# A change to a kernel

A Trainium2 kernel in raw Bass. Each change is traced through the code before it is run; then its result is given, and at the end why.

## The inputs

From the reference program:

~~~python
kernel_name = 'mk_flamingo_gated_d2_seqx_r4_5f97be'
~~~

The reference program's inputs, by name, type and shape:

~~~text
x: float32 [1, 2048, 256]
ctx_2048: float32 [1, 1601, 512]
mask_BxS2_if0: int32 [1, 1601]
g_xattn: float32 [2]
g_ffn: float32 [2]
L0_xattn_W_in: float32 [256, 256]
L0_xattn_b_in: float32 [256]
L0_xattn_g_res: float32 [256]
L0_xattn_g_init: float32 [512]
L0_ffn_base_w: float32 [256, 256]
L0_ffn_base_b: float32 [256]
L0_ffn_lora_A: float32 [256, 8]
L0_ffn_lora_B: float32 [8, 8, 256]
L0_ffn_router_w: float32 [8, 256]
L0_ffn_router_b: float32 [8]
L1_xattn_w_qkv: float32 [768, 256]
L1_xattn_w_proj: float32 [256, 256]
L1_xattn_b_proj: float32 [256]
L1_ffn_expert_weights: float32 [2048, 2]
L1_ffn_expert_indices: int32 [2048, 2]
L1_ffn_w1_A: float32 [512, 256]
L1_ffn_w1_B: float32 [512, 1024]
L1_ffn_w2_A: float32 [512, 1024]
L1_ffn_w2_B: float32 [512, 256]
~~~

## The kernel

This version passes the check below. Parts that the changes do not touch are left out, as marked.

~~~python
import math
from contextlib import ExitStack
import numpy as np
import concourse.bass as bass
from concourse import mybir
F32 = mybir.dt.float32
BF16 = mybir.dt.bfloat16
I32 = mybir.dt.int32
U32 = mybir.dt.uint32
ALU = mybir.AluOpType
ACT = mybir.ActivationFunctionType
AX = mybir.AxisListType.X
P = 128
T, C = 2048, 256
CC = C // P
NT = T // P
U = 4
NC = 1601
CT = -(-NC // P)
TAIL = NC - (CT - 1) * P
HEADS, D = 16, 16
G = 4
NG = HEADS // G
QB = 512
NQ = T // QB
KEYS = T + NC
KT = NT + CT
KPAD = KT * P
# ... lines 29 to 36 stand in the diff
NP = E // 2
R8 = 8
# ... lines 39 to 46 stand in the diff
    return P if kt < KT - 1 else TAIL
def build(nc, a, out):
# ... lines 49 to 56 stand in the diff
        def sb(name, shape, dtype=F32, stack=ctx):
            return stack.enter_context(nc.sbuf_tensor(name, shape, dtype))
        def sem(name):
            return ctx.enter_context(nc.semaphore(name))
        sc_ps = [ctx.enter_context(nc.psum_tensor(f"sc_ps{i}", [P, 2, 512], F32)) for i in range(2)]
        pv_ps = ctx.enter_context(nc.psum_tensor("pv_ps", [P, 512], F32))
        mx_ps = [ctx.enter_context(nc.psum_tensor(f"mx_ps{i}", [P, 512], F32)) for i in range(3)]
        tr_ps = mx_ps[2]
# ... lines 65 to 71 stand in the diff
        gates = sb("gates", [P, 4])
        gates_in = sb("gates_in", [P, 4])
        bn = sb("bn", [P, U, 6])
        mv = sb("mv", [P, NT, 2])
        lnv = sb("lnv", [P, NT])
        lns = sb("lns", [P, NT])
        rstd = sb("rstd", [P, NT])
# ... lines 79 to 81 left out
        tmp = [sb(f"tmp{u}", [P, C]) for u in range(U)]
        mvu = sb("mvu", [P, U, 2])
        xnew = [sb(f"xnew{u}", [P, C]) for u in range(U)]
        w_pr = sb("w_pr", [P, CC, C])
        b_pr = sb("b_pr", [P, C])
        attn = sb("attn", [P, NT, C])
# ... lines 88 to 101 stand in the diff
        for n in "abce":
            for s in ("xs_ready", "xT_mm", "hT_ready", "out_mm"):
                ph[n, s] = sem(f"{n}_{s}")
        lg_ready, ex_ready, m64_ready, m64_tr, m64_ev, lora_mm = (sem(n) for n in (
            "lg_ready", "ex_ready", "m64_ready", "m64_tr", "m64_ev", "lora_mm"))
        c_p0, c_r1, c_p1, c_p2, qk_out = (sem(n) for n in ("c_p0", "c_r1", "c_p1", "c_p2", "qk_out"))
        km_in = [sem(f"km_in{c}") for c in range(NCH)]
        kx_in = [sem(f"kx_in{c}") for c in range(NCH)]
        q_in = [sem(f"q_in{i}") for i in range(NQ)]
# ... lines 111 to 118 left out
        early = ExitStack()
        w_in = sb("w_in", [P, CC, C], F32, early)
        w_b0 = sb("w_b0", [P, CC, C + 2 * R8], F32, early)
        w_qkv = sb("w_qkv", [P, CC, 3 * C], F32, early)
        w_lb = sb("w_lb", [RK, C], F32, early)
        b_in, b_b0 = sb("b_in", [P, C], F32, early), sb("b_b0", [P, C], F32, early)
# ... lines 125 to 131 stand in the diff
        mask_i = sb("mask_i", [P, CT], I32, early)
        mask_f = sb("mask_f", [P, CT], F32, early)
        off = sb("off", [P, CT], F32, early)
        bidx = sb("bidx", [P, CT], F32, early)
        neg = sb("neg", [P, CT], F32, early)
        onesb = sb("onesb", [P, 1], BF16, early)
        bnd = sb("bnd", [P, NT], F32, early)
        off2 = sb("off2", [P, NT], F32, early)
        plug = sb("plug", [P, NT], F32, early)
        plug_i = sb("plug_i", [P, NT], U32, early)
        lg = [sb(f"lg{u}", [P, R8], F32, early) for u in range(U)]
        lmx = [sb(f"lmx{u}", [P, 1], F32, early) for u in range(U)]
        ex = [sb(f"ex{u}", [P, R8], F32, early) for u in range(U)]
        esum = [sb(f"esum{u}", [P, 1], F32, early) for u in range(U)]
        gate = [sb(f"gate{u}", [P, R8], BF16, early) for u in range(U)]
        m64 = [sb(f"m64{u}", [P, 2 * R8, R8], F32, early) for u in range(U)]
        m64T = [sb(f"m64T{u}", [RK, P], F32, early) for u in range(U)]
        later = ExitStack()
        PB = sb("PB", [P, 3, 4, T], BF16, later)
        CP = sb("CP", [P, 3, CC, CT * P], BF16, later)
        GB = sb("GB", [P, NT, C], F32, later)
        rest = [sb(f"rest{u}", [P, 4 * P], F32, later) for u in range(U)]
        later.close()
        iota = sb("iota", [P, T], F32, early)
        CK = sb("CK", [P, CT, C], F32, early)
        UU = sb("UU", [P, CT, C], F32, early)
        sb("to_PB_end", [P, 3 * 4 * T // 2 - T - 2 * CT * C], F32, early)
        HOT = sb("HOT", [P, CT, T], BF16, early)
# ... lines 160 to 164 left out
        QS = [sb(f"QS{i}", [P, G, QB], BF16, att) for i in range(NQ)]
        PX = [sb(f"PX{i}", [P, G, QB], F32, att) for i in range(PR)]
# ... lines 167 to 172 left out
        rcp = sb("rcp", [P, 4, G], F32, att)
# ... lines 174 to 183 left out
        XT = sb("XT", [P, CC, T], F32, moe)
        UT = sb("UT", [P, NP, QB], F32, moe)
        GE = [sb(f"GE{i}", [P, 2, QB], F32, moe) for i in range(2)]
        CB = sb("CB", [P, NP, QB], F32, moe)
        CB1 = sb("CB1", [P, QB], F32, moe)
        Z = sb("Z", [P, NP, QB], F32, moe)
# ... lines 190 to 203 left out
        for qb in range(NQ):
# ... lines 205 to 223 left out
        def wait_ring(pe, g, use):
            at = ring_at[use] - 3
            while at > -len(ring):
                before = ring[at]
                got = before and taken(g if at >= 0 else g - 1, before)
                if got:
                    pe.wait_ge(*got)
# ... lines 231 to 264 stand in the diff
            sp.wait_ge(pads_zero, 1)
# ... lines 266 to 293 stand in the diff
            load_q(0, 0)
            for c in range(NCH):
                load_k(KM, km_in, 0, c)
# ... lines 297 to 333 left out
            for k in range(2):
                sp.dma_start(idx[:, k, :], a["idx"][k:k + 1, :].to_broadcast([P, T])).then_inc(tok_in, 16)
                sp.dma_start(wts[:, k, :], a["wts"][k:k + 1, :].to_broadcast([P, T])).then_inc(tok_in, 16)
            with sp.Fori(0, NQ) as b:
                sp.wait_ge(y_done, b * 4 + 4 + Y0)
                sp.dma_start(out.rearrange("(j p) c -> p j c", p=P)[:, bass.ds(b * 4, 4), :],
                             X[:, bass.ds(b * 4, 4), :]).then_inc(y_out, 16)
# ... lines 341 to 363 stand in the diff
            pool.wait_ge(cv_in, 32)
            def copy_v(g, c):
                n = min(4, KT - 4 * c)
                r = P if 4 * c + n < KT else TAIL
                src = V[0:r, 4 * c:4 * c + n, bass.ds(g * G * D, G * D)].rearrange("p k (h d) -> p k h d", h=G)
# ... lines 369 to 375 left out
        @block.scalar
        def _(act):
# ... lines 378 to 385 stand in the diff
            act.dma_start(b_pr[:, :], a["b_pr"].to_broadcast([P, C])).then_inc(weights_in, 16)
            act.dma_start(b_rt[:, :], a["b_rt"].to_broadcast([P, R8])).then_inc(weights_in, 16)
            act.dma_start(g_ini[:, :], a["g_ini"].to_broadcast([P, C])).then_inc(weights_in, 16)
            act.dma_start(g_res[:, :], a["g_res"]).then_inc(weights_in, 16)
            act.dma_start(bn[:, 0, :], a["consts"][:, 0:6]).then_inc(weights_in, 16)
# ... lines 391 to 408 stand in the diff
                cols = slice(blk * QB, blk * QB + n)
                act.wait_ge(ck_tr, k + 1)
                act.activation(CP[:, 0, c, cols], tr_bank[k % 4][:, 0:n], ACT.Copy).then_inc(ck_p0, 1)
                act.wait_ge(ck_r1, k + 1)
                act.activation(CP[:, 1, c, cols], rest[k % 4][:, 0:n], ACT.Copy).then_inc(ck_p1, 1)
# ... lines 414 to 420 stand in the diff
                    ins.then_inc(ph["a", "hT_ready"], 1)
            run_slots(act, slot_a)
            def copy_hT(n, at):
                if at:
                    t, u = at
                    act.wait_ge(ph[n, "xT_mm"], t + 1)
# ... lines 427 to 441 stand in the diff
                if at := tile(i, u, 1):
                    t, w = at
                    act.wait_ge(ph["c", "out_mm"], t + 1)
                    act.activation(PB[:, 0, :, bass.ds(t * P, P)], out_bank[w].rearrange("p (k t) -> p k t", k=4), ACT.Copy).then_inc(c_p0, 1)
                if at := tile(i, u, 0):
                    t, w = at
                    act.wait_ge(c_r1, t + 1)
# ... lines 449 to 456 stand in the diff
                i = g * NQ + qb
                for kt in range(KT):
                    r = rows(kt)
                    for p in range(2):
# ... lines 461 to 463 left out
                        act.activation(PX[kt % PR][0:r, 2 * p:2 * p + 2, :], sc_ps[p][0:r, :, :], ACT.Exp,
                                       scale=D ** -0.5).then_inc(exp_done, 1)
# ... lines 466 to 472 stand in the diff
                act.activation(XT[:, :, bass.ds(b * QB + u * P, P)], mx_ps[u % 2][:, 0:C].rearrange("p (c t) -> p c t", c=CC),
                               ACT.Copy).then_inc(f_hT, 1)
            def token_block(b, last):
                for p in range(NP):
                    act.wait_ge(s1_mm, b * NP + p + 1)
# ... lines 478 to 485 left out
            with act.Fori(0, NQ - 1) as b:
                token_block(b, False)
            token_block(NQ - 1, True)
        @block.vector
# ... lines 490 to 499 stand in the diff
            def leave(n, per):
                assert cnt[0] == per, (cnt[0], per)
                fixed[0] += n * per
                base[0], cnt[0] = fixed[0], 0
# ... lines 504 to 510 stand in the diff
            v.wait_ge(cum_mm, 1)
            link(v.tensor_tensor_scan(off[:, :], ones[:, 0:CT], tr_bank[0][:, CT:2 * CT], 0.0, ALU.mult, ALU.add))
            link(v.tensor_tensor(out=off[:, :], in0=off[:, :], in1=tr_bank[0][:, CT:2 * CT], op=ALU.subtract))
# ... lines 514 to 523 stand in the diff
            link(v.tensor_scalar(crs[:, :], crs[:, :], u_scale, None, ALU.mult))
            v.wait_ge(weights_in, 16 * N_W)
# ... lines 526 to 538 stand in the diff
                cols = slice(blk * QB, blk * QB + n)
                v.wait_ge(ck_p0, k + 1)
# ... lines 541 to 554 stand in the diff
                link(v.reciprocal(rstd[:, :], lns[:, :]))
            def normalise(at, scale, done):
                if not at:
                    return
                t, u = at
                v.tensor_scalar(xs[u][:, :], X[:, t, :], mv[:, t, 0:1], scale[:, bass.ds(t, 1)],
                                ALU.subtract, ALU.mult).then_inc(done, 1)
# ... lines 562 to 569 stand in the diff
            v.tensor_scalar(lnv[:, :], rstd2[:, :], 1.0, 1e-5, ALU.mult, ALU.add).then_inc(sqrt_in, 1)
            v.wait_ge(sqrt_out, 3)
# ... lines 572 to 611 stand in the diff
                if at := tile(i, u, 0):
                    t, w = at
                    v.wait_ge(c_p0, t + 1)
                    v.tensor_tensor(out=rest[w][:, :].rearrange("p (k t) -> p k t", k=4),
                                    in0=out_bank[w].rearrange("p (k t) -> p k t", k=4), in1=PB[:, 0, :, bass.ds(t * P, P)],
                                    op=ALU.subtract).then_inc(c_r1, 1)
                    link(v.tensor_copy(V[:, t, :], tr_bank[w][:, C:2 * C]))
                    v.wait_ge(c_p1, t + 1)
                    v.tensor_tensor(out=PB[:, 2, :, bass.ds(t * P, P)], in0=rest[w][:, :].rearrange("p (k t) -> p k t", k=4),
# ... lines 621 to 628 stand in the diff
                        continue
                    c, q = divmod(n, 4 * G)
                    v.wait_ge(mx_mm, (g * NQ + qb + ahead) * M_OPS + n + 1)
                    v.reduce_max(mp[:, q, c:c + 1], ring_bank(("m", qb, kt, k))[:, 0:width(c)], AX).then_inc(mx_red, 1)
# ... lines 633 to 643 left out
                v.tensor_copy(mrow[:, :], ring_bank(("turn", qb, TURN, 0))[0:3 * G, :]).then_inc(mrow_ready, 1)
# ... lines 645 to 719 left out
            leave(NQ - 1, 2 * NP)
            token_block(NQ - 1, True)
        @block.tensor
# ... lines 723 to 729 stand in the diff
            pe.wait_ge(pads_zero, 1)
            pe.wait_ge(hot_ready, CT)
            for t in range(NT):
                for j in range(CT):
                    r = P if j < CT - 1 else TAIL
                    ins = mm2(tr_bank[1][:, t:t + 1], HOT[0:r, j, t * P:(t + 1) * P], onesb[0:r, :], j == 0, j == CT - 1)
            ins.then_inc(cnt_mm, 1)
            pe.wait_ge(cum2_in, 1)
# ... lines 738 to 744 stand in the diff
                if j:
                    ins = mm2(out_bank[j % 4][:, 0:C], lmat1, UU[:, j - 1, :], False, True)
                ins.then_inc(dep_mm, 1)
            for k in range(2 * 4):
# ... lines 749 to 753 left out
                for jj in range(min(4, CT - 4 * blk)):
                    ins = pe.transpose(tr_bank[k % 4][:, jj * P:(jj + 1) * P], CK[:, 4 * blk + jj, c * P:(c + 1) * P], ident)
                ins.then_inc(ck_tr, 1)
            pe.wait_ge(ck_p2, 8)
            def turn(n, at):
                if at:
                    t, u = at
                    pe.wait_ge(ph[n, "xs_ready"], t + 1)
                    for c in range(CC):
                        ins = pe.transpose(tr_bank[u][:, c * P:(c + 1) * P], xs[u][:, c * P:(c + 1) * P], ident)
                    ins.then_inc(ph[n, "xT_mm"], 1)
            def project(n, at, w, stop=True):
                t, u = at
                pe.wait_ge(ph[n, "hT_ready"], t + 1)
                for c in range(CC):
                    ins = mm2(out_bank[u][:, 0:C], hT[u][:, c, :], w[:, c, 0:C], c == 0, stop and c == CC - 1)
# ... lines 770 to 777 stand in the diff
            run_slots(pe, linear_slot("a", w_in))
            def base_and_router(at):
                if at:
                    t, u = at
                    pe.wait_ge(ph["b", "hT_ready"], t + 1)
                    for c in range(CC):
# ... lines 784 to 797 stand in the diff
                if at := tile(i, u, 2):
                    t, w = at
                    pe.wait_ge(ph["c", "hT_ready"], t + 1)
                    for c in range(CC):
                        mm2(tr_bank[w][:, C:2 * C], hT[w][:, c, :], w_qkv[:, c, 2 * C:3 * C], c == 0, c == CC - 1)
                    for k in range(4):
                        for c in range(CC):
# ... lines 805 to 810 stand in the diff
            def maxima(g, qb, kt, part):
                for k, (ahead, n) in list(enumerate(m_ops(kt)))[part]:
                    if isinstance(g, int) and not 0 <= g * NQ + qb + ahead < NG * NQ:
                        continue
                    c, q = divmod(n, 4 * G)
# ... lines 816 to 824 stand in the diff
            def turn_maxima(g, qb):
                pe.wait_ge(mst_ready, g * NQ + qb + 2)
                use = ("turn", qb, TURN, 0)
                wait_ring(pe, g, use)
                for t in range(4):
                    ins = pe.matmul(ring_bank(use)[0:3 * G, t * P:(t + 1) * P], mst[:, t, :, :].rearrange("p r h -> p (r h)"), ident_b[:, :],
                                    start=True, stop=True)
                ins.then_inc(mrow_mm, 1)
            def scores(g, qb, kt, p):
# ... lines 834 to 840 stand in the diff
                                    start=True, stop=True)
                ins.then_inc(qk_mm, 1)
            def weigh(g, qb, kt):
# ... lines 844 to 848 left out
                for h in range(G):
                    ins = pe.matmul(pv_ps[32 * h:32 * h + 32, :], Vg[0:r, kt, h, :], PX[kt % PR][0:r, h, :],
# ... lines 851 to 952 left out
def constants():
    logp = np.float32(-1e-3)
    dt = np.float32(-np.log(-np.expm1(logp)))
    factor = np.float64(np.exp(-dt))
    c = np.zeros((P, C_ALL), np.float32)
    q, p = np.arange(P)[:, None], np.arange(P)[None, :]
    c[:, C_ID:C_ID + P] = q == p
    c[:, C_TRI:C_TRI + P] = q <= p
    c[:, C_ONE:C_ONE + P] = 1
# ... lines 962 to 968 stand in the diff
    from concourse import mybir as _mybir
    from concourse.bass_utils import run_bass_kernel_spmd as _run
    x = {k: np.asarray(v) for k, v in inputs.items()}
    mask = np.zeros((CT * P,), np.int32)
    mask[:NC] = x["mask_BxS2_if0"][0]
# ... lines 974 to 988 stand in the diff
    }
    nc = _bacc.Bacc("TRN2", target_bir_lowering=False, num_devices=1)
# ... lines 991 to 999 left out
~~~

## The check

Each version is built for the chip and then run in the instruction-level simulator with its race detector on. The run must end, and the outputs must be finite and agree with the reference within bounds. A version can fail by a data race, a semaphore race, a deadlock, NaN or inf, wrong values, a read of memory that it has not written, or a refusal by the build. The simulator fills memory that was never written with NaN and refuses most reads of bytes that still belong to an earlier tile.

## Change 1, to the kernel above

~~~diff
--- before.py
+++ after.py
@@ -29,8 +29,9 @@
 CH = 512
 NCH = -(-KEYS // CH)
 SLOTS = 6
-K_PART = (0, 1, 2, 0, 1, 0)
-Q_PART = (0, 0, 0, 1, 1, 2)
+K_RUNS = ((0, 3), (0, 2), (0, 1))
+Q_RUNS = ((0, 3), (1, 2), (2, 1))
+K_LOADS, Q_LOADS = len(K_RUNS), SLOTS
 SR = SLOTS * D
 E, RK, FF = 8, 64, 1024
 NF = FF // P
@@ -39,8 +40,7 @@
 LN_EPS = 1e-5
 PR = 3
 C_ID, C_TRI, C_ONE, C_L0, C_L1, C_EC = 0, P, 2 * P, 3 * P, 4 * P, 5 * P
-C_IOTA = C_EC + NP
-C_ALL = C_IOTA + T
+C_ALL = C_EC + NP
 def width(c):
     return min(CH, KEYS - c * CH)
 def rows(kt):
@@ -49,8 +49,8 @@
     logp = np.float32(-1e-3)
     dt = np.float32(-np.log(-np.expm1(logp)))
     u_scale = float(np.float32(dt * np.exp(logp)) / dt)
-    qd = nc.dram_tensor("q_stack", (HEADS, SR, T), BF16)
-    kd = nc.dram_tensor("k_stack", (HEADS, SR, KPAD), BF16)
+    qd = nc.dram_tensor("q_parts", (3 * D, HEADS, T), BF16)
+    kd = nc.dram_tensor("k_parts", (3 * D, HEADS, KPAD), BF16)
     depool = nc.dram_tensor("depool", (CT * P, C), F32)
     ctx = ExitStack()
     with ctx:
@@ -65,7 +65,7 @@
         out_bank = [sc_ps[0][:, 0, :], sc_ps[0][:, 1, :], sc_ps[1][:, 0, :], sc_ps[1][:, 1, :]]
         tr_bank = [pv_ps[:, :], mx_ps[0][:, :], mx_ps[1][:, :], tr_ps[:, :]]
         X = sb("X", [P, NT, C])
-        cst = sb("cst", [P, C_IOTA])
+        cst = sb("cst", [P, C_ALL])
         ident, tri, ones = cst[:, C_ID:C_ID + P], cst[:, C_TRI:C_TRI + P], cst[:, C_ONE:C_ONE + P]
         lmat0, lmat1 = cst[:, C_L0:C_L0 + P], cst[:, C_L1:C_L1 + P]
         ident_b = sb("ident_b", [P, P], BF16)
@@ -88,14 +88,13 @@
         values = ExitStack()
         V = sb("V", [P, KT, C], F32, values)
         consts_in, x_in, ck_in, cv_in, mask_in = (sem(n) for n in ("consts_in", "x_in", "ck_in", "cv_in", "mask_in"))
-        weights_in = sem("weights_in")
+        weights_in, late_w_in, iota_ready = sem("weights_in"), sem("late_w_in"), sem("iota_ready")
         pads_zero, dve, acte, idb_ready = sem("pads_zero"), sem("dve"), sem("acte"), sem("idb_ready")
         tanh_done, sq_done = sem("tanh_done"), sem("sq_done")
         sqrt_in, sqrt_out = sem("sqrt_in"), sem("sqrt_out")
         cum_in, cum_mm, hot_ready, cnt_mm, cum2_in, cum2_mm, plug_ready = (sem(n) for n in (
             "cum_in", "cum_mm", "hot_ready", "cnt_mm", "cum2_in", "cum2_mm", "plug_ready"))
-        u_ready, dep_mm, dep_ev, dep_out, gathered, gb_ready = (sem(n) for n in (
-            "u_ready", "dep_mm", "dep_ev", "dep_out", "gathered", "gb_ready"))
+        u_ready, dep_mm, dep_ev, dep_out, gathered = (sem(n) for n in ("u_ready", "dep_mm", "dep_ev", "dep_out", "gathered"))
         ck_tr, ck_p0, ck_r1, ck_p1, ck_p2 = (sem(n) for n in ("ck_tr", "ck_p0", "ck_r1", "ck_p1", "ck_p2"))
         ck_out = sem("ck_out")
         ph = {}
@@ -125,7 +124,9 @@
         b_rt = sb("b_rt", [P, R8], F32, early)
         g_ini = sb("g_ini", [P, C], F32, early)
         g_res = sb("g_res", [P, CC], F32, early)
-        ss = sb("ss", [P, CT, 2], F32, early)
+        ss = sb("ss", [P, CT], F32, early)
+        bnc = sb("bnc", [P, CT, 6], F32, early)
+        mvc = sb("mvc", [P, CT, 2], F32, early)
         crs = sb("crs", [P, CT], F32, early)
         crt = sb("crt", [P, CT], F32, early)
         sq_junk = sb("sq_junk", [P, C], F32, early)
@@ -231,34 +232,35 @@
                     return
                 at -= 3
         XT_AT = [6, 12, 18, 24]
-        N_W = 13
+        DEP_PIECES = [slice(0, 5), slice(5, 9), slice(9, CT)]
+        N_W = 11
         TOKB = [slice(4 * i, 4 * i + 4) for i in range(NQ)]
         BODIES = NT // U
+        LOOPED = BODIES - 2
         def tile(i, u, ahead):
             t = i * U + u + ahead
             if isinstance(i, int) and not 0 <= t < NT:
                 return None
             return t, (u + ahead) % U
         def run_slots(eng, slot, enter=None, leave=None, mark=None):
-            for i in (-1,):
-                for u in range(U):
-                    slot(i, u)
+            for u in range(-2, U):
+                slot(-1, u)
             if mark:
                 mark()
-            with eng.Fori(0, BODIES - 1) as i:
+            with eng.Fori(0, LOOPED) as i:
                 if enter:
                     enter(i)
                 for u in range(U):
                     slot(i, u)
             if leave:
                 leave()
-            for u in range(U):
-                slot(BODIES - 1, u)
+            for i in range(LOOPED, BODIES):
+                for u in range(U):
+                    slot(i, u)
         @block.sync
         def _(sp):
-            sp.dma_start(cst[:, :], a["consts"][:, 0:C_IOTA]).then_inc(consts_in, 16)
+            sp.dma_start(cst[:, :], a["consts"][:, :]).then_inc(consts_in, 16)
             sp.dma_start(mask_i[:, :], a["mask"]).then_inc(mask_in, 16)
-            sp.dma_start(iota[:, :], a["consts"][:, C_IOTA:C_ALL]).then_inc(consts_in, 16)
             full = (CT - 1) * P
             sp.dma_start(CK[:, 0:CT - 1, :], a["ctx"][0:full, 0:C].rearrange("(j p) c -> p j c", p=P)).then_inc(ck_in, 16)
             sp.dma_start(V[:, NT:KT - 1, :], a["ctx"][0:full, C:2 * C].rearrange("(j p) c -> p j c", p=P)).then_inc(cv_in, 16)
@@ -266,28 +268,37 @@
             sp.dma_start(CK[0:TAIL, CT - 1, :], a["ctx"][full:NC, 0:C]).then_inc(ck_in, 16)
             sp.dma_start(V[0:TAIL, KT - 1, :], a["ctx"][full:NC, C:2 * C]).then_inc(cv_in, 16)
             sp.dma_start(X[:, :, :], a["x"].rearrange("(j p) c -> p j c", p=P)).then_inc(x_in, 16)
-            sp.wait_ge(dep_ev, CT)
-            sp.dma_start(depool.rearrange("(j p) c -> p j c", p=P), UU[:, :, :]).then_inc(dep_out, 16)
+            sp.dma_start(w_qkv[:, :, :], a["w_qkv"].rearrange("(c p) n -> p c n", p=P)).then_inc(late_w_in, 16)
+            sp.dma_start(w_pr[:, :, :], a["w_pr"].rearrange("(c p) n -> p c n", p=P)).then_inc(late_w_in, 16)
+            for j in DEP_PIECES:
+                sp.wait_ge(dep_ev, j.stop)
+                sp.dma_start(depool.rearrange("(j p) c -> p j c", p=P)[:, j, :], UU[:, j, :]).then_inc(dep_out, 16)
             sp.wait_ge(ck_p2, 2 * 4)
-            for s in range(SLOTS):
-                for c in range(CC):
-                    sp.dma_start(kd[8 * c:8 * c + 8, D * s:D * s + D, T:KPAD], CP[:, K_PART[s], c, :]).then_inc(ck_out, 16)
+            for s in range(3):
+                sp.dma_start(kd[D * s:D * s + D].rearrange("(c d) h t -> (d h) c t", c=CC)[:, :, T:KPAD], CP[:, s, :, :]).then_inc(ck_out, 16)
             with sp.Fori(0, NT // U) as i:
                 sp.wait_ge(c_p2, i * U + U)
                 tok = bass.ds(i * QB, QB)
-                for s in range(SLOTS):
-                    for c in range(CC):
-                        sp.dma_start(kd[8 * c:8 * c + 8, D * s:D * s + D, tok], PB[:, K_PART[s], CC + c, tok]).then_inc(qk_out, 16)
-                        sp.dma_start(qd[8 * c:8 * c + 8, D * s:D * s + D, tok], PB[:, Q_PART[s], c, tok]).then_inc(qk_out, 16)
-            sp.wait_ge(ck_out, 16 * SLOTS * CC)
-            sp.wait_ge(qk_out, 16 * SLOTS * CC * 2 * (NT // U))
+                for s in range(3):
+                    sp.dma_start(kd[D * s:D * s + D].rearrange("(c d) h t -> (d h) c t", c=CC)[:, :, tok], PB[:, s, CC:2 * CC, tok]).then_inc(qk_out, 16)
+                    sp.dma_start(qd[D * s:D * s + D].rearrange("(c d) h t -> (d h) c t", c=CC)[:, :, tok], PB[:, s, 0:CC, tok]).then_inc(qk_out, 16)
+            sp.wait_ge(ck_out, 16 * 3)
+            sp.wait_ge(qk_out, 16 * 6 * BODIES)
             sp.wait_ge(c_p2, NT)
             def load_q(g, qb):
-                sp.dma_start(QS[qb][0:SR, :, :], qd[bass.ds(g * G, G), :, qb * QB:(qb + 1) * QB]
-                             .rearrange("h p q -> p h q")).then_inc(q_in[qb], 16)
+                at = 0
+                for part, n in Q_RUNS:
+                    for _ in range(n):
+                        src = qd[D * part:D * part + D, bass.ds(g * G, G), qb * QB:(qb + 1) * QB]
+                        sp.dma_start(QS[qb][at:at + D, :, :], src).then_inc(q_in[qb], 16)
+                        at += D
             def load_k(dst, done, g, c):
                 cols = slice(c * CH, c * CH + width(c))
-                sp.dma_start(dst[0:SR, :, cols], kd[bass.ds(g * G, G), :, cols].rearrange("h p k -> p h k")).then_inc(done[c], 16)
+                at = 0
+                for part, n in K_RUNS:
+                    src = kd[D * part:D * (part + n), bass.ds(g * G, G), cols]
+                    sp.dma_start(dst[at:at + n * D, :, cols], src).then_inc(done[c], 16)
+                    at += n * D
             def load_m(j):
                 sp.wait_ge(mrow_ready, j + 1)
                 sp.dma_start(QS[(j if isinstance(j, int) else 0) % NQ][SR:SR + 3, :, :], mrow[:, :]).then_inc(m_in, 16)
@@ -341,23 +352,20 @@
             sp.wait_ge(y_out, 16 * NQ)
         @block.gpsimd
         def _(pool):
+            pool.iota(iota[:, :], [[1, T]], 0, 0, allow_small_or_imprecise_dtypes=True).then_inc(iota_ready, 1)
             pool.memset(CK[:, CT - 1, :], 0.0)
             pool.memset(V[:, KT - 1, :], 0.0)
             for u in range(U):
                 pool.memset(m64[u][:, R8:2 * R8, :], 0.0)
             pool.memset(onesb[:, :], 1.0).then_inc(pads_zero, 1)
-            pool.wait_ge(dep_out, 16)
+            pool.wait_ge(dep_out, 16 * len(DEP_PIECES))
             pool.wait_ge(plug_ready, 1)
             for t in range(NT):
                 pool.indirect_dma_start(out=GB[:, t, :], out_offset=None, in_=depool[:, :],
                                         in_offset=bass.IndirectOffsetOnAxis(ap=plug_i[:, t:t + 1], axis=0)).then_inc(gathered, 16)
-            pool.wait_ge(gathered, 16 * NT)
-            pool.wait_ge(weights_in, 16 * N_W)
-            pool.tensor_tensor(out=GB[:, :, :], in0=GB[:, :, :], in1=b_in[:, :].unsqueeze(1).to_broadcast([P, NT, C]),
-                               op=ALU.add).then_inc(gb_ready, 1)
             pool.wait_ge(c_p2, NT)
-            pool.wait_ge(qk_out, 16 * SLOTS * CC * 2 * (NT // U))
-            pool.wait_ge(ck_out, 16 * SLOTS * CC)
+            pool.wait_ge(qk_out, 16 * 6 * BODIES)
+            pool.wait_ge(ck_out, 16 * 3)
             pool.memset(KX[SR:SR + 32, :, :], 1.0).then_inc(fill_done, 1)
             pool.wait_ge(fill_done, 1)
             pool.memset(Vg[:, :, :, D:2 * D], 1.0).then_inc(fill_done, 1)
@@ -378,8 +386,6 @@
             act.dma_start(gates_in[:, 0:4], a["gates"].to_broadcast([P, 4])).then_inc(weights_in, 16)
             act.dma_start(w_in[:, :, :], a["w_in"].rearrange("(c p) n -> p c n", p=P)).then_inc(weights_in, 16)
             act.dma_start(w_b0[:, :, :], a["w_b0"].rearrange("(c p) n -> p c n", p=P)).then_inc(weights_in, 16)
-            act.dma_start(w_qkv[:, :, :], a["w_qkv"].rearrange("(c p) n -> p c n", p=P)).then_inc(weights_in, 16)
-            act.dma_start(w_pr[:, :, :], a["w_pr"].rearrange("(c p) n -> p c n", p=P)).then_inc(weights_in, 16)
             act.dma_start(w_lb[:, :], a["w_lb"]).then_inc(weights_in, 16)
             act.dma_start(b_in[:, :], a["b_in"].to_broadcast([P, C])).then_inc(weights_in, 16)
             act.dma_start(b_b0[:, :], a["b_b0"].to_broadcast([P, C])).then_inc(weights_in, 16)
@@ -391,18 +397,13 @@
             act.wait_ge(weights_in, 16 * N_W)
             act.activation(gates[:, :], gates_in[:, :], ACT.Tanh).then_inc(tanh_done, 1)
             act.wait_ge(ck_in, 32)
-            act.wait_ge(cv_in, 32)
             for j in range(CT):
-                for h, src in enumerate((CK[:, j, :], V[:, NT + j, :])):
-                    act.activation(sq_junk[:, :], src, ACT.Square, accum_out=ss[:, j, h:h + 1]).then_inc(sq_done, 1)
-                    act.wait_ge(sq_done, 2 * j + h + 1)
+                act.activation(sq_junk[:, :], CK[:, j, :], ACT.Square, accum_out=ss[:, j:j + 1]).then_inc(sq_done, 1)
+                act.wait_ge(sq_done, j + 1)
             def sqrt(dst, src, n):
                 act.wait_ge(sqrt_in, n)
                 act.activation(dst, src, ACT.Sqrt).then_inc(sqrt_out, 1)
             sqrt(crt[:, :], crs[:, :], 1)
-            for j in range(CT):
-                act.wait_ge(dep_mm, min(j + 2, CT))
-                act.activation(UU[:, j, :], out_bank[j % 4][:, 0:C], ACT.Copy).then_inc(dep_ev, 1)
             for k in range(2 * 4):
                 blk, c = divmod(k, CC)
                 n = min(4, CT - 4 * blk) * P
@@ -414,7 +415,7 @@
             sqrt(lns[:, :], lnv[:, :], 2)
             sqrt(lns[:, :], lnv[:, :], 3)
             def slot_a(i, u):
-                if at := tile(i, u, 3):
+                if at := tile(i, u, 4):
                     act.wait_ge(ph["a", "xT_mm"], at[0] + 1)
                     for c in range(CC):
                         ins = act.activation(hT[at[1]][:, c, :], tr_bank[at[1]][:, c * P:(c + 1) * P], ACT.Copy, scale=g_res[:, c:c + 1])
@@ -427,15 +428,15 @@
                     act.activation(hT[u][:, :, :].rearrange("p c t -> p (c t)"), tr_bank[u][:, 0:C], ACT.Copy).then_inc(ph[n, "hT_ready"], 1)
             sqrt(lns[:, :], lnv[:, :], 4)
             def slot_b(i, u):
-                if at := tile(i, u, 2):
+                if at := tile(i, u, 3):
                     t, w = at
                     act.wait_ge(lg_ready, t + 1)
                     act.activation(ex[w][:, :], lg[w][:, :], ACT.Exp, accum_out=esum[w][:, :]).then_inc(ex_ready, 1)
-                if at := tile(i, u, 1):
+                if at := tile(i, u, 2):
                     t, w = at
                     act.wait_ge(m64_tr, t + 1)
                     act.activation(m64T[w][:, :], tr_bank[w][0:RK, C:C + P], ACT.Copy, scale=2.0).then_inc(m64_ev, 1)
-                copy_hT("b", tile(i, u, 4))
+                copy_hT("b", tile(i, u, 5))
             run_slots(act, slot_b)
             sqrt(lns[:, :], lnv[:, :], 5)
             def slot_c(i, u):
@@ -449,8 +450,8 @@
                     act.activation(PB[:, 1, :, bass.ds(t * P, P)], rest[w][:, :].rearrange("p (k t) -> p k t", k=4), ACT.Copy).then_inc(c_p1, 1)
                 copy_hT("c", tile(i, u, 3))
             run_slots(act, slot_c)
-            act.wait_ge(qk_out, 16 * SLOTS * CC * 2 * (NT // U))
-            act.wait_ge(ck_out, 16 * SLOTS * CC)
+            act.wait_ge(qk_out, 16 * 6 * BODIES)
+            act.wait_ge(ck_out, 16 * 3)
             act.wait_ge(c_p2, NT)
             act.sem_inc(exp_done, EXP0)
             def block_exps(g, qb):
@@ -466,7 +467,7 @@
             with act.Fori(0, NG) as g:
                 for qb in range(NQ):
                     block_exps(g, qb)
-            run_slots(act, lambda i, u: copy_hT("e", tile(i, u, 3)))
+            run_slots(act, lambda i, u: copy_hT("e", tile(i, u, 4)))
             sqrt(lns[:, :], lnv[:, :], 6)
             def keep_xT(b, u):
                 act.wait_ge(f_tr, b * 4 + u + 1)
@@ -490,10 +491,14 @@
         def _(v):
             cnt = [0]
             base = [0]
-            def link(ins):
+            def steps(ins):
                 cnt[0] += 1
                 ins.then_inc(dve, 1)
-                v.wait_ge(dve, base[0] + cnt[0])
+                return cnt[0]
+            def after(n):
+                v.wait_ge(dve, base[0] + n)
+            def link(ins):
+                after(steps(ins))
             def enter(i, per):
                 base[0] = fixed[0] + i * per
                 cnt[0] = 0
@@ -504,7 +509,7 @@
             def mark():
                 fixed[0] = base[0] + cnt[0]
             fixed = [0]
-            v.wait_ge(consts_in, 32)
+            v.wait_ge(consts_in, 16)
             link(v.tensor_copy(ident_b[:, :], ident))
             v.wait_ge(mask_in, 16)
             v.tensor_copy(mask_f[:, :], mask_i[:, :]).then_inc(cum_in, 1)
@@ -514,10 +519,28 @@
             link(v.scalar_tensor_tensor(out=bidx[:, :], in0=off[:, :], scalar=-1.0, in1=tr_bank[0][:, 0:CT], op0=ALU.add, op1=ALU.add))
             link(v.tensor_scalar(neg[:, :], bidx[:, :], 0.0, float(T), ALU.is_lt, ALU.mult))
             link(v.tensor_tensor(out=bidx[:, :], in0=bidx[:, :], in1=neg[:, :], op=ALU.add))
+            v.wait_ge(iota_ready, 1)
             for j in range(CT):
                 v.tensor_scalar(HOT[:, j, :], iota[:, :], bidx[:, j:j + 1], None, ALU.is_equal).then_inc(hot_ready, 1)
-            v.wait_ge(sq_done, 2 * CT)
-            link(v.tensor_tensor(out=crs[:, :], in0=ss[:, :, 0], in1=ss[:, :, 1], op=ALU.add))
+            v.wait_ge(cnt_mm, 1)
+            v.tensor_scalar(bnd[:, :], tr_bank[1][:, 0:NT], 1.0, None, ALU.min).then_inc(cum2_in, 1)
+            v.wait_ge(cum2_mm, 1)
+            link(v.tensor_tensor_scan(off2[:, :], ones[:, 0:NT], tr_bank[2][:, NT:2 * NT], 0.0, ALU.mult, ALU.add))
+            link(v.tensor_tensor(out=off2[:, :], in0=off2[:, :], in1=tr_bank[2][:, NT:2 * NT], op=ALU.subtract))
+            link(v.scalar_tensor_tensor(out=plug[:, :], in0=off2[:, :], scalar=-1.0, in1=tr_bank[2][:, 0:NT], op0=ALU.add, op1=ALU.add))
+            v.tensor_scalar(plug_i[:, :], plug[:, :], 0.0, float(NC - 1), ALU.max, ALU.min).then_inc(plug_ready, 1)
+            v.wait_ge(cv_in, 32)
+            for j in range(CT):
+                steps(v.bn_stats(bnc[:, j, :], V[:, NT + j, :]))
+                if j:
+                    after(cnt[0] - 1)
+                    steps(v.bn_aggr(mvc[:, j - 1, :], bnc[:, j - 1, :]))
+            after(cnt[0])
+            link(v.bn_aggr(mvc[:, CT - 1, :], bnc[:, CT - 1, :]))
+            link(v.tensor_tensor(out=crt[:, :], in0=mvc[:, :, 0], in1=mvc[:, :, 0], op=ALU.mult))
+            link(v.tensor_tensor(out=crt[:, :], in0=crt[:, :], in1=mvc[:, :, 1], op=ALU.add))
+            v.wait_ge(sq_done, CT)
+            link(v.scalar_tensor_tensor(out=crs[:, :], in0=crt[:, :], scalar=float(C), in1=ss[:, :], op0=ALU.mult, op1=ALU.add))
             v.tensor_scalar(crs[:, :], crs[:, :], 1.0 / (2 * C), 1e-5, ALU.mult, ALU.add).then_inc(sqrt_in, 1)
             v.wait_ge(sqrt_out, 1)
             link(v.reciprocal(crs[:, :], crt[:, :]))
@@ -526,13 +549,11 @@
             for j in range(CT):
                 v.scalar_tensor_tensor(out=UU[:, j, :], in0=CK[:, j, :], scalar=crs[:, j:j + 1], in1=g_ini[:, :],
                                        op0=ALU.mult, op1=ALU.mult).then_inc(u_ready, 1)
-            v.wait_ge(cnt_mm, 1)
-            v.tensor_scalar(bnd[:, :], tr_bank[1][:, 0:NT], 1.0, None, ALU.min).then_inc(cum2_in, 1)
-            v.wait_ge(cum2_mm, 1)
-            link(v.tensor_tensor_scan(off2[:, :], ones[:, 0:NT], tr_bank[2][:, NT:2 * NT], 0.0, ALU.mult, ALU.add))
-            link(v.tensor_tensor(out=off2[:, :], in0=off2[:, :], in1=tr_bank[2][:, NT:2 * NT], op=ALU.subtract))
-            link(v.scalar_tensor_tensor(out=plug[:, :], in0=off2[:, :], scalar=-1.0, in1=tr_bank[2][:, 0:NT], op0=ALU.add, op1=ALU.add))
-            v.tensor_scalar(plug_i[:, :], plug[:, :], 0.0, float(NC - 1), ALU.max, ALU.min).then_inc(plug_ready, 1)
+            for j in range(CT):
+                v.wait_ge(dep_mm, min(j + 2, CT))
+                v.tensor_tensor(out=UU[:, j, :].rearrange("p (h d) -> p d h", h=HEADS),
+                                in0=out_bank[j % 4][:, 0:C].rearrange("p (d h) -> p d h", h=HEADS),
+                                in1=b_in[:, :].rearrange("p (h d) -> p d h", h=HEADS), op=ALU.add).then_inc(dep_ev, 1)
             for k in range(2 * 4):
                 blk, c = divmod(k, CC)
                 n = min(4, CT - 4 * blk) * P
@@ -541,14 +562,38 @@
                 v.tensor_tensor(out=rest[k % 4][:, 0:n], in0=tr_bank[k % 4][:, 0:n], in1=CP[:, 0, c, cols], op=ALU.subtract).then_inc(ck_r1, 1)
                 v.wait_ge(ck_p1, k + 1)
                 v.tensor_tensor(out=CP[:, 2, c, cols], in0=rest[k % 4][:, 0:n], in1=CP[:, 1, c, cols], op=ALU.subtract).then_inc(ck_p2, 1)
-            def update(u, t, o, bias, gate):
-                link(v.tensor_tensor(out=tmp[u][:, :], in0=o, in1=bias, op=ALU.add))
-                link(v.scalar_tensor_tensor(out=xnew[u][:, :], in0=tmp[u][:, :], scalar=gates[:, gate:gate + 1], in1=X[:, t, :], op0=ALU.mult, op1=ALU.add))
-                link(v.bn_stats(bn[:, u, :], xnew[u][:, :]))
-                v.tensor_scalar(X[:, t, :], xnew[u][:, :], 1.0, None, ALU.mult).then_inc(dve, 1)
-                cnt[0] += 1
-                link(v.bn_aggr(mvu[:, u, :], bn[:, u, :]))
-                link(v.tensor_scalar(mv[:, t, :], mvu[:, u, :], 1.0, None, ALU.mult))
+            def update(fresh, stats, n, bias, gate, beside, source, ahead):
+                beside = iter(beside)
+                def between():
+                    for step in beside:
+                        step()
+                        return
+                if stats:
+                    ts, us = stats
+                    n_stats = steps(v.bn_stats(bn[:, us, :], xnew[us][:, :]))
+                if fresh:
+                    tf, uf = fresh
+                    v.wait_ge(lora_mm if n == "b" else ph[n, "out_mm"], tf + 1)
+                    n_sum = steps(v.tensor_tensor(out=tmp[uf][:, :], in0=out_bank[uf][:, 0:C], in1=bias(tf), op=ALU.add))
+                between()
+                if stats:
+                    after(n_stats)
+                    steps(v.tensor_scalar(X[:, ts, :], xnew[us][:, :], 1.0, None, ALU.mult))
+                    n_aggr = steps(v.bn_aggr(mvu[:, us, :], bn[:, us, :]))
+                between()
+                if fresh:
+                    after(n_sum)
+                    n_new = steps(v.scalar_tensor_tensor(out=xnew[uf][:, :], in0=tmp[uf][:, :], scalar=gates[:, gate:gate + 1],
+                                                         in1=X[:, tf, :], op0=ALU.mult, op1=ALU.add))
+                between()
+                if stats:
+                    after(n_aggr)
+                    steps(v.tensor_scalar(mv[:, ts, :], mvu[:, us, :], 1.0, None, ALU.mult))
+                for step in beside:
+                    step()
+                source(ahead)
+                if fresh:
+                    after(n_new)
             def layernorm_scale(n):
                 v.tensor_scalar(lnv[:, :], mv[:, :, 1], 1.0, LN_EPS, ALU.mult, ALU.add).then_inc(sqrt_in, 1)
                 v.wait_ge(sqrt_out, n)
@@ -562,8 +607,12 @@
             v.wait_ge(x_in, 16)
             mark()
             for t in range(NT):
-                link(v.bn_stats(bn[:, t % U, :], X[:, t, :]))
-                link(v.bn_aggr(mv[:, t, :], bn[:, t % U, :]))
+                steps(v.bn_stats(bn[:, t % U, :], X[:, t, :]))
+                if t:
+                    after(cnt[0] - 1)
+                    steps(v.bn_aggr(mv[:, t - 1, :], bn[:, (t - 1) % U, :]))
+            after(cnt[0])
+            link(v.bn_aggr(mv[:, NT - 1, :], bn[:, (NT - 1) % U, :]))
             layernorm_scale(2)
             link(v.tensor_tensor(out=rstd2[:, :], in0=rstd[:, :], in1=rstd[:, :], op=ALU.mult))
             link(v.tensor_tensor(out=rstd2[:, :], in0=rstd2[:, :], in1=mv[:, :, 1], op=ALU.mult))
@@ -572,40 +621,60 @@
             link(v.reciprocal(rstd2[:, :], lns[:, :]))
             link(v.tensor_tensor(out=rstd[:, :], in0=rstd[:, :], in1=rstd2[:, :], op=ALU.mult))
             v.wait_ge(tanh_done, 1)
-            v.wait_ge(gb_ready, 1)
-            def slots(slot, per):
-                run_slots(v, slot, lambda i: enter(i, per * U), lambda: leave(BODIES - 1, per * U), mark)
+            def slots(slot, per, ready=lambda: None):
+                def full():
+                    mark()
+                    ready()
+                run_slots(v, slot, lambda i: enter(i, per * U), lambda: leave(LOOPED, per * U), full)
+                after(cnt[0])
                 mark()
-            def linear_slots(n, source, bias, gate):
+            def linear_slots(n, source, bias, gate, ready=lambda: None):
                 def slot(i, u):
-                    if at := tile(i, u, 0):
-                        t, w = at
-                        v.wait_ge(ph[n, "out_mm"], t + 1)
-                        update(w, t, out_bank[w][:, 0:C], bias(t), gate)
-                    source(tile(i, u, 4))
-                slots(slot, 6)
-            linear_slots("a", lambda at: normalise(at, rstd, ph["a", "xs_ready"]), lambda t: GB[:, t, :], 0)
+                    fresh, stats = tile(i, u, 1), tile(i, u, 0)
+                    update(fresh, stats, n, bias, gate, [], source, tile(i, u, 5))
+                slots(slot, 6, ready)
+            linear_slots("a", lambda at: normalise(at, rstd, ph["a", "xs_ready"]), lambda t: GB[:, t, :], 0,
+                         lambda: v.wait_ge(gathered, 16 * NT))
             layernorm_scale(4)
             def slot_b(i, u):
-                if at := tile(i, u, 2):
-                    t, w = at
-                    v.wait_ge(ph["b", "out_mm"], t + 1)
-                    link(v.tensor_tensor(out=lg[w][:, :], in0=out_bank[w][:, C:C + R8], in1=b_rt[:, :], op=ALU.add))
-                    link(v.reduce_max(lmx[w][:, :], lg[w][:, :], AX))
-                    v.tensor_scalar(lg[w][:, :], lg[w][:, :], lmx[w][:, :], None, ALU.subtract).then_inc(lg_ready, 1)
-                if at := tile(i, u, 1):
-                    t, w = at
-                    v.wait_ge(ex_ready, t + 1)
-                    link(v.reciprocal(esum[w][:, :], esum[w][:, :]))
-                    link(v.tensor_scalar(gate[w][:, :], ex[w][:, :], esum[w][:, :], None, ALU.mult))
-                    v.tensor_tensor(out=m64[w][:, 0:R8, :],
-                                    in0=out_bank[w][:, C + R8:C + 2 * R8].unsqueeze(1).to_broadcast([P, R8, R8]),
-                                    in1=gate[w][:, :].unsqueeze(2).to_broadcast([P, R8, R8]), op=ALU.mult).then_inc(m64_ready, 1)
-                if at := tile(i, u, 0):
-                    t, w = at
-                    v.wait_ge(lora_mm, t + 1)
-                    update(w, t, out_bank[w][:, 0:C], b_b0[:, :], 1)
-                normalise(tile(i, u, 4), rstd, ph["b", "xs_ready"])
+                beside = []
+                at3, at2 = tile(i, u, 3), tile(i, u, 2)
+                number = {}
+                if at3:
+                    t3, w3 = at3
+                    def logits():
+                        v.wait_ge(ph["b", "out_mm"], t3 + 1)
+                        number["lg"] = steps(v.tensor_tensor(out=lg[w3][:, :], in0=out_bank[w3][:, C:C + R8], in1=b_rt[:, :], op=ALU.add))
+                    def logits_max():
+                        after(number["lg"])
+                        number["max"] = steps(v.reduce_max(lmx[w3][:, :], lg[w3][:, :], AX))
+                    def logits_less_max():
+                        after(number["max"])
+                        v.tensor_scalar(lg[w3][:, :], lg[w3][:, :], lmx[w3][:, :], None, ALU.subtract).then_inc(lg_ready, 1)
+                if at2:
+                    t2, w2 = at2
+                    def one_over_sum():
+                        v.wait_ge(ex_ready, t2 + 1)
+                        number["rcp"] = steps(v.reciprocal(esum[w2][:, :], esum[w2][:, :]))
+                    def gate_weights():
+                        after(number["rcp"])
+                        number["gate"] = steps(v.tensor_scalar(gate[w2][:, :], ex[w2][:, :], esum[w2][:, :], None, ALU.mult))
+                    def gated_rows():
+                        after(number["gate"])
+                        v.tensor_tensor(out=m64[w2][:, 0:R8, :],
+                                        in0=out_bank[w2][:, C + R8:C + 2 * R8].unsqueeze(1).to_broadcast([P, R8, R8]),
+                                        in1=gate[w2][:, :].unsqueeze(2).to_broadcast([P, R8, R8]), op=ALU.mult).then_inc(m64_ready, 1)
+                if at2:
+                    one_over_sum()
+                if at3:
+                    logits()
+                if at2:
+                    gate_weights()
+                    beside.append(gated_rows)
+                if at3:
+                    beside += [logits_max, logits_less_max]
+                update(tile(i, u, 1), tile(i, u, 0), "b", lambda t: b_b0[:, :], 1, beside,
+                       lambda at: normalise(at, rstd, ph["b", "xs_ready"]), tile(i, u, 6))
             slots(slot_b, 10)
             layernorm_scale(5)
             def slot_c(i, u):
@@ -621,8 +690,8 @@
                                     in1=PB[:, 1, :, bass.ds(t * P, P)], op=ALU.subtract).then_inc(c_p2, 1)
                 normalise(tile(i, u, 4), rstd, ph["c", "xs_ready"])
             slots(slot_c, 1)
-            v.wait_ge(qk_out, 16 * SLOTS * CC * 2 * (NT // U))
-            v.wait_ge(ck_out, 16 * SLOTS * CC)
+            v.wait_ge(qk_out, 16 * 6 * BODIES)
+            v.wait_ge(ck_out, 16 * 3)
             def maxima(g, qb, kt, part=slice(0, None)):
                 for k, (ahead, n) in list(enumerate(m_ops(kt)))[part]:
                     if isinstance(g, int) and not 0 <= g * NQ + qb + ahead < NG * NQ:
@@ -723,7 +792,7 @@
         def _(pe):
             def mm2(o, l, r, start=True, stop=True):
                 return pe.matmul(o, l, r, start=start, stop=stop)
-            pe.wait_ge(consts_in, 32)
+            pe.wait_ge(consts_in, 16)
             pe.wait_ge(cum_in, 1)
             mm2(tr_bank[0][:, 0:CT], tri, mask_f[:, :])
             mm2(tr_bank[0][:, CT:2 * CT], ones, mask_f[:, :]).then_inc(cum_mm, 1)
@@ -738,7 +807,7 @@
             mm2(tr_bank[2][:, 0:NT], tri, bnd[:, :])
             mm2(tr_bank[2][:, NT:2 * NT], ones, bnd[:, :]).then_inc(cum2_mm, 1)
             for j in range(CT):
-                pe.wait_ge(u_ready, CT)
+                pe.wait_ge(u_ready, j + 1)
                 if j >= 4:
                     pe.wait_ge(dep_ev, j - 3)
                 ins = mm2(out_bank[j % 4][:, 0:C], lmat0, UU[:, j, :], True, j == 0)
@@ -770,8 +839,8 @@
                 return ins
             def linear_slot(n, w):
                 def slot(i, u):
-                    turn(n, tile(i, u, 3))
-                    if at := tile(i, u, 2):
+                    turn(n, tile(i, u, 4))
+                    if at := tile(i, u, 3):
                         project(n, at, w).then_inc(ph[n, "out_mm"], 1)
                 return slot
             pe.wait_ge(weights_in, 16 * N_W)
@@ -784,14 +853,16 @@
                         mm2(out_bank[u][:, C:C + 2 * R8], hT[u][:, c, :], w_b0[:, c, C:C + 2 * R8], c == 0, c == CC - 1)
                     project("b", at, w_b0, stop=False).then_inc(ph["b", "out_mm"], 1)
             def slot_b(i, u):
-                base_and_router(tile(i, u, 3))
-                if at := tile(i, u, 1):
+                at = tile(i, u, 2)
+                if at:
                     t, w = at
                     pe.wait_ge(m64_ready, t + 1)
                     pe.transpose(tr_bank[w][:, C:C + P], m64[w][:, :, :].rearrange("p e r -> p (e r)"), ident).then_inc(m64_tr, 1)
+                turn("b", tile(i, u, 5))
+                base_and_router(tile(i, u, 4))
+                if at:
                     pe.wait_ge(m64_ev, t + 1)
                     mm2(out_bank[w][:, 0:C], m64T[w][:, :], w_lb[:, :], False, True).then_inc(lora_mm, 1)
-                turn("b", tile(i, u, 4))
             run_slots(pe, slot_b)
             def slot_c(i, u):
                 turn("c", tile(i, u, 3))
@@ -805,6 +876,7 @@
                             ins = mm2(out_bank[w][:, k * P:(k + 1) * P], w_qkv[:, c, k * P:(k + 1) * P], hT[w][:, c, :],
                                       c == 0, c == CC - 1)
                     ins.then_inc(ph["c", "out_mm"], 1)
+            pe.wait_ge(late_w_in, 32)
             run_slots(pe, slot_c)
             pe.wait_ge(c_p2, NT)
             pe.sem_inc(pv_mm, PV0)
@@ -816,9 +888,9 @@
                     t, h = divmod(q, G)
                     gj, qj = g + (qb + ahead) // NQ, (qb + ahead) % NQ
                     if n == 0:
-                        pe.wait_ge(q_in[qj], 16 * (gj + 1))
+                        pe.wait_ge(q_in[qj], 16 * Q_LOADS * (gj + 1))
                     if q == 0 and qj == 0:
-                        pe.wait_ge(km_in[c], 16 * (gj + 1))
+                        pe.wait_ge(km_in[c], 16 * K_LOADS * (gj + 1))
                     wait_ring(pe, g, ("m", qb, kt, k))
                     pe.matmul(ring_bank(("m", qb, kt, k))[:, 0:width(c)], QS[qj][0:SR, h, t * P:(t + 1) * P],
                               KM[0:SR, h, c * CH:c * CH + width(c)], start=True, stop=True).then_inc(mx_mm, 1)
@@ -834,7 +906,7 @@
                 i = g * NQ + qb
                 r = rows(kt)
                 if qb == 0 and p == 0 and kt % 4 == 0:
-                    pe.wait_ge(kx_in[kt // 4], 16 * (g + 1))
+                    pe.wait_ge(kx_in[kt // 4], 16 * K_LOADS * (g + 1))
                 pe.wait_ge(exp_done, i * 2 * KT + 2 * kt + p - 1 + EXP0)
                 for h in (2 * p, 2 * p + 1):
                     ins = pe.matmul(sc_ps[p][0:r, h % 2, :], KX[0:SR + 3, h, kt * P:kt * P + r], QS[qb][0:SR + 3, h, :],
@@ -962,7 +1034,6 @@
     c[:, C_L0:C_L0 + P] = np.where(q <= p, factor ** np.maximum(p - q, 0), 0)
     c[:, C_L1:C_L1 + P] = factor ** (p + P - q)
     c[:, C_EC:C_EC + NP] = 2 * np.arange(NP)[None, :] + q // RK
-    c[:, C_IOTA:] = np.arange(T)
     return c
 def kernel(**inputs):
     import concourse.bacc as _bacc
@@ -974,15 +1045,18 @@
     w1b = np.zeros((E, P, FF), np.float32)
     for e in range(E):
         w1b[e, RK * (e % 2):RK * (e % 2) + RK] = x["L1_ffn_w1_B"].reshape(E, RK, FF)[e]
+    w_qkv = x["L1_xattn_w_qkv"].T
+    def by_dim(w):
+        return w.reshape(-1, HEADS, D).transpose(0, 2, 1).reshape(-1, C)
     arrays = {
-        "x": x["x"][0], "ctx": x["ctx_2048"][0], "mask": mask.reshape(CT, P).T, "consts": constants(),
+        "x": x["x"][0], "ctx": np.concatenate([by_dim(x["ctx_2048"][0, :, :C]), x["ctx_2048"][0, :, C:]], 1), "mask": mask.reshape(CT, P).T, "consts": constants(),
         "gates": np.stack([x["g_xattn"], x["g_ffn"]], 1).reshape(1, 4),
         "w_in": x["L0_xattn_W_in"].T, "b_in": x["L0_xattn_b_in"][None], "g_res": x["L0_xattn_g_res"].reshape(CC, P).T,
-        "g_ini": x["L0_xattn_g_init"][None, :C],
+        "g_ini": by_dim(x["L0_xattn_g_init"][None, :C]),
         "w_b0": np.concatenate([x["L0_ffn_base_w"].T, x["L0_ffn_router_w"].T, x["L0_ffn_lora_A"]], 1),
         "b_b0": x["L0_ffn_base_b"][None], "b_rt": x["L0_ffn_router_b"][None],
         "w_lb": x["L0_ffn_lora_B"].reshape(RK, C),
-        "w_qkv": x["L1_xattn_w_qkv"].T, "w_pr": x["L1_xattn_w_proj"].T, "b_pr": x["L1_xattn_b_proj"][None],
+        "w_qkv": np.concatenate([by_dim(w_qkv[:, :C]), by_dim(w_qkv[:, C:2 * C]), w_qkv[:, 2 * C:]], 1), "w_pr": x["L1_xattn_w_proj"].T, "b_pr": x["L1_xattn_b_proj"][None],
         "idx": x["L1_ffn_expert_indices"].T, "wts": x["L1_ffn_expert_weights"].T,
         "w1a": x["L1_ffn_w1_A"].T, "w1b": w1b,
         "w2a": x["L1_ffn_w2_A"].reshape(E, RK, FF).transpose(2, 0, 1), "w2b": x["L1_ffn_w2_B"],
~~~

### Trace

1. The hunks in order.
 - Constants: `K_PART`/`Q_PART` become run tables; `K_LOADS` = 3, `Q_LOADS` = 6; `C_IOTA` goes.
 - DRAM `qd`, `kd` become (48, 16, T) and (48, 16, KPAD); `cst` keeps its width.
 - Semaphores: `late_w_in`, `iota_ready` added, `gb_ready` removed.
 - SBUF: `ss` halves; `bnc`, `mvc` added.
 - `run_slots`: prologue from u = -2, loop 2 trips, epilogue 2 bodies; `N_W` = 11; `DEP_PIECES`.
 - SP: iota load gone; weights moved here; depool in three pieces; new stack stores and loads.
 - Pool: makes iota; the `GB` + `b_in` add and the wait on `gathered` are removed.
 - ACT: squares only for `CK`; `UU` eviction removed; slot offsets +1.
 - DVE: split waits, `bn_stats` on `V`, `UU` eviction with bias, pipelined `update`, new slot b.
 - PE: `u_ready` per j, slot offsets, `late_w_in`, load counts.
 - Host: `by_dim` permutations of K, Q, `ctx` and `g_ini`.

2. Weight counts. The ACT queue loads gates_in, w_in, w_b0, w_lb, b_in, b_b0, b_pr, b_rt, g_ini, g_res and bn: 11, equal to `N_W`. `w_qkv` and `w_pr` give 32 on `late_w_in`, and PE waits 32 before slot c. `consts_in` now gets 16, and both printed waits ask 16.

3. Iota. Pool writes `iota` with [[1, T]] and increments `iota_ready`; DVE waits 1 before the first `HOT`. fp32 holds 0..2047 exactly. This closes at `v.wait_ge(iota_ready, 1)`.

4. Space. CT = 13, KT = 29. The early part ends at `HOT`. Persistent tensors: X 16384, cst 2576, ident_b 256, xs and hT 8192 (their declarations are left out; size assumed), tmp 4096, xnew 4096, w_pr 2048, b_pr 1024, attn 16384, V 29696, small ones about 550: about 85300. Early ones before: 20702 (w_qkv 6144, w_b0 2176, m64 and m64T 4096, w_in 2048, six of about 1 KiB, small ones). The PB region is 49152 and HOT 53248. The sum is about 208400 against about 212800. Added: 312 + 104 - 52 = 364 bytes. That leaves about 4000 bytes, less padding and left-out small tensors; no overflow shows.

5. Row norm. Does the aggregation read unfinished stats? stats0 is step 1, stats1 step 2, `after(1)`, aggr0 step 3; stats2 step 4, `after(3)` covers stats1. The last pair has `after(cnt[0])` and `link`. C * (mean² + var) + ss over 2C is the mean square of 512 columns. `ss` is covered by `sq_done` = CT. The padded V rows are zeroed. Closed.

6. UU eviction. Could DVE overwrite `UU[:, j]` before matmul j + 1 reads it? It waits `dep_mm` ≥ j + 2: j = 0 needs 2, j = 6 needs 8, j = 12 needs 13. PE at j = 4 needs `dep_ev` ≥ 1, which DVE gives after `dep_mm` ≥ 2: no cycle. The bank view (d h) and UU view (h d) both give [p, d, h], so columns return to original order and match `b_in`. Pieces wait 5, 9, 13; `dep_out` is awaited at 48. Right.

7. Stack layout. New channel is d*16 + h. Chunk c, partition p gives d = 8c + p//16, h = p%16, which is "(c d) h t -> (d h) c t". `K_RUNS` load parts 0,1,2,0,1,0; `Q_RUNS` load 0,0,0,1,1,2: the old tables. Store increments: `ck_out` 3 DMAs, `qk_out` 6 per body over 4 bodies. Loads into `km_in` and `kx_in` are 3 per group, `q_in` 6 per group, and the waits use the same factors.

8. `GB`. Its bytes lie under `HOT`: GB starts 19968 bytes after PB's end and `HOT` spans 53248 from there. Gathers wait `plug_ready`, which DVE gives after `cnt_mm`, so the last PE read of `HOT` precedes them. Writing is safe. Who orders the reads? The old `v.wait_ge(gb_ready, 1)` stood before phase a. Now the only DVE wait is `lambda: v.wait_ge(gathered, 16 * NT)`, passed as `ready`.

9. Where `ready` runs: `slots` passes `full` as `mark`; `full` calls `mark()` then `ready()`. `run_slots` does `for u in range(-2, U): slot(-1, u)` first and only then `if mark: mark()`. So six prologue slots precede the wait. Is any of them a reader of `GB`?
 `fresh = tile(i, u, 1)`, t = i*U + u + 1, with i = -1:
 - u = -2: t = -5, None.
 - u = -1: t = -4, None.
 - u = 0: t = -3; u = 1: -2; u = 2: -1; all None.
 - u = 3: t = 0, which satisfies `0 <= t < NT`, so fresh = (0, 0).
 In that slot `update` waits `ph["a", "out_mm"]` ≥ 1 and issues `tensor_tensor(out=tmp[0], in0=out_bank[0][:, 0:C], in1=bias(0))`, and bias(0) is `GB[:, 0, :]`. The wait on `gathered` comes after this instruction on DVE.

10. Does another edge order gather 0 before that read? `out_mm` comes from PE, which waited `hT_ready`, `xs_ready`, `weights_in` and `ck_p2`. ACT's `hT_ready` rests on `xT_mm`. `xs_ready` is DVE's own. None of the printed waits on those chains names `gathered`; Pool's wait on it was deleted. `tanh_done` rests on weights only. DVE does precede the gathers through `plug_ready` and `dep_ev`, but that orders DVE before Pool, not the landing before DVE. The Trainium skill states that data of a DMA has landed only once its full semaphore count has arrived. The gather into `GB[:, 0, :]` and DVE's read are unordered.

11. Which symptom? DVE has eight `ck` rounds, 32 stats steps and the layernorm chain between `dep_ev` and the read, while gather 0 needs the depool stores and one SWDGE DMA. In time gather 0 may well have landed, so values may be right; the missing order stands on any schedule. If it has not landed, the bytes hold old `HOT` data.

12. Remaining slots. Phase a, slot cur: DVE normalises cur + 5 into xs[(cur+1)%4] after waiting `out_mm` of cur + 1, which follows that transpose. PE projects cur + 3 into the bank of cur - 1 after `xs_ready` for cur + 4, issued by DVE in slot cur - 1, after the sum of cur - 1 in slot cur - 2. Steps per slot: stats, sum, X, aggr, new, mv = 6; phase b adds rcp, lg, gate, max = 10, as passed. Loop trips are 2 and `leave(LOOPED, ...)` agrees.

13. Weighing. Counts, layout and slot accounting hold. The one fault met is the read of `GB[:, 0, :]` in prologue slot u = 3, ahead of the only wait on the gathers. It is unordered on every schedule, so the race detector is expected to report a data race between the indirect DMA and the DVE add. A stale-tile or wrong-value symptom is less likely.

Verdict before the run: it fails with a data race (chance of passing: 6 in 100).

### Result

The version failed with a data race.

~~~text
RaceCondition: Single-core race (core 0)
READ(GB) without proper synchronization with prior op WRITE(GB) that updates gathered to 16, but this READ only waited on gathered >= 0. The prior op is SDMA packets on SWDGE queue 0 (qPoolDynamic) engines 0,1,2,3,4,5,6,7,8,9,10,11,12,13,14,15 (#0 on engine 0).
Prior Instruction I-647 :  PL DMACopy out=[dt.float32@GB_set:[[4096, 128], [1, 256]]] in=[dt.float32@depool_set:[[256, 1664], [1, 256]], dt.uint32@plug_i_set:[[16, 128], [1, 1]], R[Pool_last_index_645]] queue=qPoolDynamic mode=Copy oob_is_err=True cce_op=AluOpType.bypass single_packet=False ant_dge_precooked=False  update:S[gathered]+=16
Current Instruction I-3061 : DVE TensorTensor wait:S[a_out_mm]>=1 out=[dt.float32@tmp0_set:[[256, 128], [1, 256]]] in=[dt.float32@sc_ps0_set:[[1024, 128], [1, 256]], dt.float32@GB_set:[[4096, 128], [1, 256]]] op=AluOpType.add  update:S[dve]++1
~~~

## Trying a fix

Step 9 found this fault. I-647 is the gather into `GB`, which updates `gathered` to 16. I-3061 is the DVE add into `tmp0` in prologue slot u = 3, which waits only on `a_out_mm` and has seen `gathered` >= 0. The wait must precede the prologue.

~~~diff
--- before.py
+++ after.py
@@ -623,8 +623,6 @@
             v.wait_ge(tanh_done, 1)
             def slots(slot, per, ready=lambda: None):
-                def full():
-                    mark()
-                    ready()
-                run_slots(v, slot, lambda i: enter(i, per * U), lambda: leave(LOOPED, per * U), full)
+                ready()
+                run_slots(v, slot, lambda i: enter(i, per * U), lambda: leave(LOOPED, per * U), mark)
                 after(cnt[0])
                 mark()
~~~

DVE now waits for `gathered` at 16 * NT, all sixteen gathers, before any slot of phase a, so every read of `GB` follows every landing. The gathers need only `plug_ready` and `dep_ev`, both given earlier on DVE, so no deadlock arises. No count or space changes, and `mark` still runs between prologue and loop. The remaining risk is a second fault in later phases, above all in left-out lines. Chance of passing: 80 in 100.

The patched version passed the check.

The run confirms that `ready()` before `run_slots` orders every gather before the add; on a chip it was not run. It cures the fault with more order than needed: four `normalise` calls in slots u = -1 to 2 now wait too. A wait at the head of slot u = 3 would keep them free, so "The wait must precede the prologue" asked for more than the fault needs: the wait must precede the add in slot u = 3. The forecast's "need only `plug_ready` and `dep_ev`" leaves out `pool.wait_ge(dep_out, 16 * len(DEP_PIECES))`, which `dep_ev` leads to.

## Why change 1 failed

The rule comes from the Trainium skill's page on DMA: data has landed only at the full semaphore count, so a reader that comes after a wait for that count, its own or one of another engine that a semaphore passes on, is ordered behind the landing. Before the change, Pool waited for every gather, added `b_in` and raised `gb_ready`, and DVE waited for that before phase a. A chip is exposed too: late rows would feed old `HOT` bytes into the sum. How often that would happen was not run.

The trace in hindsight. Steps 9 and 10 decided it, and both hold.

Step 4 says "six of about 1 KiB"; the printed early tensors of 1024 bytes are five: `w_lb`, `b_in`, `b_b0`, `g_ini`, `sq_junk`. Its total of 20702 is still right with 1118 bytes of small ones. Step 4 also assumed the left-out `xs` and `hT` sizes; the build went through, so the space doubt is settled. Step 11's timing was a guess, and the result does not settle it. The patched version's pass supports the closings of steps 5, 6, 7 and 12 in the simulator.

To carry over. When a wait is moved into a hook of a pipelined loop, or slot offsets around such a hook move, work out which prologue slot first reads the DMA's buffer and whether the hook runs before that slot.
